# A change to a kernel

A Trainium2 kernel in raw Bass. Each change is traced through the code before it is run; then its result is given, and at the end why.

## The inputs

From the reference program:

~~~python
kernel_name = 'mk_cond_resid_d1_seqx_r2_73e926'
_drawn_inputs = setup_inputs
def setup_inputs(seed: int=0):
    np.random.seed(seed)
    _w = jnp.asarray
    def _rec_inputs():
        import jax
        import jax.numpy as jnp
        _rk = jax.random.key(seed)
        x = 0.0001044 + 1 * jax.random.normal(jax.random.fold_in(_rk, 1), (16, 512, 512), jnp.float32)
        _lenS = 512 - jax.random.randint(jax.random.fold_in(_rk, 7), (16,), 0, max(1, 512 // 4) + 1, jnp.int32)
        _lenS2 = 512 - jax.random.randint(jax.random.fold_in(_rk, 8), (16,), 0, max(1, 512 // 4) + 1, jnp.int32)
        cond_1024 = 0.00141218 + 0.997886 * jax.random.normal(jax.random.fold_in(_rk, 11), (16, 512), jnp.float32)
        return (x, cond_1024)
    x, cond_1024 = _rec_inputs()
    def _L0_cond_setup():
        import jax, jax.numpy as jnp
        import numpy as np
        B, T, C = (64, 256, 512)
        key = jax.random.key(seed)
        ks = jax.random.split(key, 17)
        s_in = 1.0 / np.sqrt(C)
        def lin(kw, kb, fan_in):
            s = 1.0 / np.sqrt(fan_in)
            W = jax.random.uniform(kw, (C, fan_in), jnp.float32, -s, s)
            b = jax.random.uniform(kb, (C,), jnp.float32, -s, s)
            return (W, b)
        Wxz, bxz = lin(ks[0], ks[1], C)
        Whz, bhz = lin(ks[2], ks[3], C)
        Wxr, bxr = lin(ks[4], ks[5], C)
        Whr, bhr = lin(ks[6], ks[7], C)
        Wxh, bxh = lin(ks[8], ks[9], C)
        Whh, bhh = lin(ks[10], ks[11], C)
        Whq, bhq = lin(ks[12], ks[13], C)
        X = jax.random.normal(ks[14], (B, T, C), jnp.float32)
        h0 = jax.random.normal(ks[15], (B, C), jnp.float32)
        return {'X': X, 'h0': h0, 'Wxz': Wxz, 'bxz': bxz, 'Whz': Whz, 'bhz': bhz, 'Wxr': Wxr, 'bxr': bxr, 'Whr': Whr, 'bhr': bhr, 'Wxh': Wxh, 'bxh': bxh, 'Whh': Whh, 'bhh': bhh, 'Whq': Whq, 'bhq': bhq}
    _L0_cond_all = _L0_cond_setup()
    _L0_cond_in = {k: v for k, v in _L0_cond_all.items() if k in ('Wxz', 'bxz', 'Whz', 'bhz', 'Wxr', 'bxr', 'Whr', 'bhr', 'Wxh', 'bxh', 'Whh', 'bhh', 'Whq', 'bhq')}
    del _L0_cond_all
    return {'x': x, 'cond_1024': cond_1024, 'L0_cond_Wxz': _L0_cond_in['Wxz'], 'L0_cond_bxz': _L0_cond_in['bxz'], 'L0_cond_Whz': _L0_cond_in['Whz'], 'L0_cond_bhz': _L0_cond_in['bhz'], 'L0_cond_Wxr': _L0_cond_in['Wxr'], 'L0_cond_bxr': _L0_cond_in['bxr'], 'L0_cond_Whr': _L0_cond_in['Whr'], 'L0_cond_bhr': _L0_cond_in['bhr'], 'L0_cond_Wxh': _L0_cond_in['Wxh'], 'L0_cond_bxh': _L0_cond_in['bxh'], 'L0_cond_Whh': _L0_cond_in['Whh'], 'L0_cond_bhh': _L0_cond_in['bhh'], 'L0_cond_Whq': _L0_cond_in['Whq'], 'L0_cond_bhq': _L0_cond_in['bhq']}
def setup_inputs(seed=0):
    import zlib
    import numpy as np
    out = dict(_drawn_inputs(seed))
    spreads = {}
    factors = {'cond_1024': 3.353,
     'L0_cond_bxz': 22.801,
     'L0_cond_Whz': 4.098,
     'L0_cond_bhz': 24.378,
     'L0_cond_Wxr': 8.0,
     'L0_cond_bxr': 200.0,
     'L0_cond_Whr': 8.0,
     'L0_cond_bhr': 200.0,
     'L0_cond_bxh': 4.701,
     'L0_cond_bhh': 4.614}
    for name, (base, spread) in spreads.items():
        noise = np.random.default_rng([zlib.crc32(name.encode()), seed]).standard_normal(out[name].shape)
        drawn = base * np.exp(spread * noise) if base else spread * noise
        out[name] = jnp.asarray(drawn.astype(out[name].dtype))
    for name, factor in factors.items():
        out[name] = (out[name] * factor).astype(out[name].dtype)
    return out
~~~

## The kernel

This version passes the check below. Lines that stand in the diff are not repeated here, as marked.

~~~python
from contextlib import ExitStack
import concourse.bass as bass
from concourse import mybir
F32 = mybir.dt.float32
ALU = mybir.AluOpType
ACT = mybir.ActivationFunctionType
P = 128
G = 4
Q = 32
B = 16
C = G * P
R, Z, H = range(3)
PARTS = [(0, 1), (1, 2), (2, 4)]
N = len(PARTS)
def gru(nc, x_t, x_res, h0, w_x, w_h, w_q, b_gate, b_out, out):
# ... lines 16 to 40 stand in the diff
        pre_t = [sb(f"pre_t{g}", [P, G, Q]) for g in range(3)]
        r_gate = sb("r_gate", [P, G, B])
        z_gate = sb("z_gate", [P, G, B])
        z_not = sb("z_not", [P, G, B])
# ... lines 45 to 58 stand in the diff
        bias_loaded = sem("bias_loaded")
# ... lines 60 to 66 stand in the diff
        xr_used = sem("xr_used")
        s1_ready = sem("s1_ready")
        s2_ready = sem("s2_ready")
        s4_ready = sem("s4_ready")
        s3_ready = sem("s3_ready")
        xb_loaded = sem("xb_loaded")
        xb_used = sem("xb_used")
        p1_done = sem("p1_done")
        p56_done = sem("p56_done")
# ... lines 76 to 85 stand in the diff
        stored = [sem("stored0"), sem("stored1")]
        pre_done = [sem("r_pre_done"), sem("z_pre_done"), sem("h_pre_done")]
        r_turned = [sem(f"r_turned{h}") for h in range(N)]
        z_turned = sem("z_turned")
        h_turned = [sem(f"h_turned{h}") for h in range(N)]
        r_ready = [sem(f"r_ready{h}") for h in range(N)]
        z_ready = sem("z_ready")
        cand_ready = [sem(f"cand_ready{h}") for h in range(N)]
        reset_ready = [sem(f"reset_ready{h}") for h in range(N)]
# ... lines 95 to 104 stand in the diff
        def turn_loop(eng, turn):
            turn(0, first=True, last=False)
            with eng.Fori(1, turns - 1) as i:
                turn(i, first=False, last=False)
            turn(turns - 1, first=False, last=True)
        @block.sync
        def _(sp):
# ... lines 112 to 202 stand in the diff
                if first and c == 0:
                    pe.wait_ge(wh_loaded[g], 16)
                for m in range(G):
                    for h, (a, _) in enumerate(PARTS):
                        if m == a and g == R:
                            pe.wait_ge(state_ready[h], t + 1)
                        if m == a and g == H:
                            pe.wait_ge(reset_ready[h], t + 1)
                    if g == H:
                        of = reset_state[:, m, B:2 * B] if s == 0 else reset_state[:, m, :]
                    else:
# ... lines 214 to 338 stand in the diff
                        act.wait_ge(r_turned[h], t + 1)
                        nc.scalar.activation(r_gate[:, a:b], pre_t[R][:, a:b, mine], ACT.Sigmoid
                                             ).then_inc(r_ready[h], 1)
# ... lines 342 to 388 stand in the diff
                nc.vector.tensor_tensor(fresh[:, a:b], z_not[:, a:b], cand[:, a:b], ALU.mult
                                        ).then_inc(fresh_ready[h], 1)
            def renew(t, h, new):
                a, b = PARTS[h]
                dve.wait_ge(fresh_ready[h], t + 1)
                nc.vector.tensor_tensor(new[:, a:b], fresh[:, a:b], kept[:, a:b], ALU.add
                                        ).then_inc(state_ready[h], 1)
            def turn(i, first, last):
                for c in range(4):
# ... lines 398 to 409 stand in the diff
                    for h, (a, b) in enumerate(PARTS):
                        dve.wait_ge(r_ready[h], t + 1)
                        nc.vector.tensor_tensor(reset_state[:, a:b, B:2 * B], r_gate[:, a:b], old[:, a:b], ALU.mult
# ... lines 413 to 420 stand in the diff
                    for h in range(N):
                        turn_pre(H, par, PARTS[h], h_turned[h])
                    take_fresh(t, 0)
                    take_fresh(t, 1)
                    renew(t, 0, new)
                    take_fresh(t, 2)
                    renew(t, 1, new)
                    renew(t, 2, new)
# ... lines 429 to 443 stand in the diff
            turn_loop(dve, turn)
            add_y(pairs - 1, 1, turns)
_W = "L0_cond_"
def kernel(**inputs):
    import numpy as _np
    import concourse.bacc as _bacc
    from concourse import mybir as _mybir
    from concourse.bass_utils import run_bass_kernel_spmd as _run
    x = _np.asarray(inputs["x"])
    batch, steps, chans = x.shape
    pairs = steps // 2
    def by_block(v):
        return v.reshape(*v.shape[:-1], G, Q, G).swapaxes(-1, -2).reshape(v.shape)
    def weight(name, blocked):
        w = _np.asarray(inputs[_W + name]).T.reshape(P, G, C)
# ... lines 459 to 477 stand in the diff
    for name, v in data.items():
        v = _np.ascontiguousarray(v)
# ... lines 480 to 486 stand in the diff
    return _np.ascontiguousarray(y.transpose(3, 0, 2, 1, 4)).reshape(batch, steps, chans)
~~~

## The check

Each version is built for the chip and then run in the instruction-level simulator with its race detector on. The run must end, and the outputs must be finite and agree with the reference within bounds. A version can fail by a data race, a semaphore race, a deadlock, NaN or inf, wrong values, a read of memory that it has not written, or a refusal by the build. The simulator fills memory that was never written with NaN and refuses most reads of bytes that still belong to an earlier tile. The race detector takes semaphore waits and drains, with what follows from them, as order. Queue order serves between TensorE's matmuls and transposes, except in the row-tile case below; on another engine it does not order a compute instruction's write after an earlier compute instruction's read, whatever the distance. It also counts as data races, when nothing orders them, two engines on one PSUM bank and 32-partition quadrant, reads included; two matmuls from different row tiles of one tiling mode into one bank and quadrant; and two Pool instructions in which different Q7 cores both read or both write the same 16 partitions, the cores being counted from each operand's start partition. A wait on an engine's compute instruction covers its earlier compute instructions. Most reads of SBUF or PSUM bytes last written under another tensor's name are refused, padding included.

## Change 1, to the kernel above

~~~diff
--- before.py
+++ after.py
@@ -16,25 +16,27 @@
     turns = x_t.shape[0]
     pairs = 2 * turns
     half = G // 2
+    W = P + P // 2
+    CW = G * W
     with ExitStack() as ctx:
         def sb(name, shape):
             return ctx.enter_context(nc.sbuf_tensor(name, shape, F32))
-        def bank(name):
-            return ctx.enter_context(nc.psum_tensor(name, [P, 512], F32))
+        def bank(name, banks=1):
+            return ctx.enter_context(nc.psum_tensor(name, [P, 512 * banks], F32))
         def sem(name):
             return ctx.enter_context(nc.semaphore(name))
-        wx = [sb(f"wx{g}", [P, G, C]) for g in range(3)]
+        wx = [sb(f"wx_{n}", [P, G, CW]) for n in "vu"]
         wh = [sb(f"wh{g}", [P, G, C]) for g in range(3)]
         wq = sb("wq", [P, G, C])
-        w_sum = [sb(f"t{n}", [P, half, C]) for n in range(1, 5)]
-        bias_in = sb("bias_in", [P, 2, 3, P])
-        bias_rows = sb("bias_rows", [P, 3, P])
+        w_sum = [sb(f"t{n}", [P, half, CW]) for n in range(1, 5)]
+        bias_in = sb("bias_in", [P, 2, 2, W])
+        bias_rows = sb("bias_rows", [P, 2, W])
         bias_out = sb("bias_out", [P, P])
         xr = sb("xr", [P, 2, G, Q])
-        x_b = sb("x_b", [P, G, Q])
+        x_b1 = sb("x_b1", [P, half, Q])
         x_sum = {n: sb(f"s{n}", [P, half, Q]) for n in range(1, 5)}
-        p16 = sb("p16", [P, P])
-        p167 = sb("p167", [P, P])
+        p16 = sb("p16", [P, W])
+        p167 = sb("p167", [P, W])
         y_io = sb("y_io", [P, 2, P])
         states = sb("states", [P, 2, G, 3 * B])
         reset_state = sb("reset_state", [P, G, 2 * B])
@@ -45,14 +47,13 @@
         cand = sb("cand", [P, G, B])
         kept = sb("kept", [P, G, B])
         fresh = sb("fresh", [P, G, B])
-        rh_bank = [bank(f"rh_bank{a}") for a in range(2)]
-        z_bank = [bank(f"z_bank{a}") for a in range(2)]
+        gates = [bank(f"gates{a}", 2) for a in range(2)]
         y_bank = bank("y_bank")
         p16_bank = bank("p16_bank")
         p5_bank = bank("p5_bank")
         p7_bank = bank("p7_bank")
         zeroed = sem("zeroed")
-        wx_loaded = [sem(f"wx_loaded{g}") for g in range(3)]
+        wx_loaded = [sem("wv_loaded"), sem("wu_loaded")]
         wh_loaded = [sem(f"wh_loaded{g}") for g in range(3)]
         wq_loaded = sem("wq_loaded")
         t_ready = [sem(f"t{n}_ready") for n in range(1, 5)]
@@ -60,7 +61,7 @@
         bias_ready = sem("bias_ready")
         h0_loaded = sem("h0_loaded")
         banks_primed = sem("banks_primed")
-        r_filled = sem("r_filled")
+        u_filled = sem("u_filled")
         p5_filled = sem("p5_filled")
         y_filled = sem("y_filled")
         xr_loaded = sem("xr_loaded")
@@ -76,10 +77,10 @@
         p7_done = sem("p7_done")
         p16_copied = sem("p16_copied")
         p167_ready = sem("p167_ready")
-        za_put = sem("za_put")
-        ha_put = sem("ha_put")
-        zb_put = sem("zb_put")
-        hb_put = sem("hb_put")
+        va_put = sem("va_put")
+        ua_put = sem("ua_put")
+        vb_put = sem("vb_put")
+        ub_put = sem("ub_put")
         y_loaded = [sem("y_loaded0"), sem("y_loaded1")]
         y_projected = sem("y_projected")
         y_added = sem("y_added")
@@ -95,10 +96,23 @@
         fresh_ready = [sem(f"fresh_ready{h}") for h in range(N)]
         state_ready = [sem(f"state_ready{h}") for h in range(N)]
         block = ctx.enter_context(nc.Block())
+        Z_AT = 512 - P
+        R_AT = (512, 512 + W)
+        H_AT = 512 + P // 2
         def flat(t):
             return t.rearrange("p m b -> p (m b)")
-        def gate_bank(g, par):
-            return z_bank[par][:, 0:P] if g == Z else rh_bank[par][:, (0 if g == R else P):(P if g == R else 2 * P)]
+        def v_cols(par):
+            return gates[par][:, Z_AT:Z_AT + W]
+        def u_cols(par):
+            return gates[par][:, H_AT:H_AT + W]
+        def gate_rows(g, par, rows):
+            if g == R:
+                return gates[par][rows, 512:512 + 2 * W].rearrange("p (a c) -> p a c", a=2)[:, :, 0:P // 2]
+            at = Z_AT if g == Z else H_AT
+            return gates[par][rows, at:at + P]
+        def gate_part(g, par, a, b):
+            at = R_AT[a // half] - (a // half) * (P // 2) if g == R else Z_AT if g == Z else H_AT
+            return gates[par][:, at + Q * a:at + Q * b]
         def state_before(c):
             par, s = divmod(c, 2)
             return states[:, 1 - par, :, 2 * B:3 * B] if s == 0 else states[:, par, :, B:2 * B]
@@ -112,91 +126,93 @@
             def load_xr(n):
                 sp.dma_start(xr[:], x_t[n]).then_inc(xr_loaded, 16)
             def load_xb(n):
-                sp.dma_start(x_b[:], x_t[n][:, 1]).then_inc(xb_loaded, 16)
+                sp.dma_start(x_b1[:], x_t[n][:, 1, half:G]).then_inc(xb_loaded, 16)
             def load_res(k, par):
                 sp.dma_start(y_io[:, par], x_res[k]).then_inc(y_loaded[par], 16)
+            def store(k, par):
+                sp.wait_ge(y_added, k + 1)
+                sp.dma_start(out[k], y_io[:, par]).then_inc(stored[par], 16)
             def turn(i, first, last):
                 if not last:
                     sp.wait_ge(xr_used, i + 1)
                     sp.wait_ge(s3_ready, i + 1)
                     load_xr(i + 1)
                 for par in range(2):
-                    k = 2 * i + par
                     if par == 1 and not last:
                         sp.wait_ge(xb_used, i + 1)
                         load_xb(i + 1)
-                    if not (first and par == 0):
-                        sp.wait_ge(y_added, k)
-                        sp.dma_start(out[k - 1], y_io[:, 1 - par]).then_inc(stored[1 - par], 16)
-                        if not (last and par == 1):
-                            sp.wait_ge(stored[1 - par], 16 * (i + par))
-                            load_res(k + 1, 1 - par)
+                    if not first:
+                        store(2 * i - 2 + par, par)
+                        sp.wait_ge(stored[par], 16 * i)
+                        load_res(2 * i + par, par)
             load_xr(0)
-            load_xb(0)
-            for g in (Z, H):
-                sp.dma_start(wx[g][:], w_x[g]).then_inc(wx_loaded[g], 16)
+            sp.dma_start(wx[0][:], w_x[0]).then_inc(wx_loaded[0], 16)
             sp.dma_start(bias_in[:], b_gate).then_inc(bias_loaded, 16)
-            sp.dma_start(wx[R][:], w_x[R]).then_inc(wx_loaded[R], 16)
+            sp.dma_start(wx[1][:], w_x[1]).then_inc(wx_loaded[1], 16)
             sp.wait_ge(zeroed, 2)
             sp.dma_start(states[:, 1, :, 2 * B:3 * B], h0).then_inc(h0_loaded, 16)
             for g in range(3):
                 sp.dma_start(wh[g][:], w_h[g]).then_inc(wh_loaded[g], 16)
+            load_xb(0)
             sp.dma_start(bias_out[:], b_out).then_inc(wq_loaded, 16)
             sp.dma_start(wq[:], w_q).then_inc(wq_loaded, 16)
             load_res(0, 0)
             load_res(1, 1)
             turn_loop(sp, turn)
-            sp.wait_ge(y_added, pairs)
-            sp.dma_start(out[pairs - 1], y_io[:, 1]).then_inc(stored[1], 16)
+            for par in range(2):
+                store(pairs - 2 + par, par)
             for par in range(2):
                 sp.wait_ge(stored[par], 16 * turns)
         @block.gpsimd
         def _(pool):
-            def sums(n, first=False):
-                x_a0, x_a1, x_b0, x_b1 = xr[:, 0, 0:half], xr[:, 0, half:G], xr[:, 1, 0:half], xr[:, 1, half:G]
+            def sums_12(n):
                 pool.wait_ge(xr_loaded, 16 * (n + 1))
-                nc.gpsimd.tensor_tensor(x_sum[1][:], x_b0, x_b1, ALU.add).then_inc(s1_ready, 1)
+                nc.gpsimd.tensor_tensor(x_sum[1][:], xr[:, 1, 0:half], xr[:, 1, half:G], ALU.add).then_inc(s1_ready, 1)
                 pool.wait_ge(s1_ready, n + 1)
-                nc.gpsimd.tensor_tensor(x_sum[2][:], x_sum[1][:], x_a0, ALU.subtract).then_inc(s2_ready, 1)
+                nc.gpsimd.tensor_tensor(x_sum[2][:], x_sum[1][:], xr[:, 0, 0:half], ALU.subtract).then_inc(s2_ready, 1)
+            def sum_4(n):
                 pool.wait_ge(s2_ready, n + 1)
-                nc.gpsimd.tensor_tensor(x_sum[4][:], x_a1, x_sum[2][:], ALU.subtract).then_inc(s4_ready, 1)
-                if not first:
-                    pool.wait_ge(p7_done, n)
-                nc.gpsimd.tensor_tensor(x_sum[3][:], x_a0, x_b0, ALU.subtract).then_inc(s3_ready, 1)
+                nc.gpsimd.tensor_tensor(x_sum[4][:], xr[:, 0, half:G], x_sum[2][:], ALU.subtract).then_inc(s4_ready, 1)
+            def sum_3():
+                nc.gpsimd.tensor_tensor(x_sum[3][:], xr[:, 0, 0:half], xr[:, 1, 0:half], ALU.subtract
+                                        ).then_inc(s3_ready, 1)
             def turn(i, first, last):
                 if not last:
-                    sums(i + 1)
+                    pool.wait_ge(state_ready[N - 1], 4 * i + 3)
+                    sums_12(i + 1)
+                    pool.wait_ge(state_ready[N - 1], 4 * i + 4)
+                    sum_4(i + 1)
+                    pool.wait_ge(p7_done, i + 1)
+                    sum_3()
             nc.gpsimd.memset(states[:], 0.0).then_inc(zeroed, 1)
             nc.gpsimd.memset(reset_state[:], 0.0).then_inc(zeroed, 1)
-            sums(0, first=True)
-            pool.wait_ge(wx_loaded[H], 16)
-            nc.gpsimd.tensor_tensor(w_sum[2][:], wx[H][:, half:G], wx[H][:, 0:half], ALU.subtract
+            sums_12(0)
+            sum_3()
+            pool.wait_ge(wx_loaded[1], 16)
+            nc.gpsimd.tensor_tensor(w_sum[2][:], wx[1][:, half:G], wx[1][:, 0:half], ALU.subtract
                                     ).then_inc(t_ready[2], 1)
+            pool.wait_ge(t_ready[1], 1)
+            nc.gpsimd.tensor_tensor(w_sum[3][:], wx[0][:, half:G], w_sum[1][:], ALU.subtract).then_inc(t_ready[3], 1)
             turn_loop(pool, turn)
         @block.tensor
         def _(pe):
-            def project_r(par, first, end):
-                of = xr[:, 0] if par == 0 else x_b
+            ALL, WIDE, NARROW = (0, W), (0, P), (P, W)
+            def products(to, at, of, w, m, cols, start=False, stop=False):
+                a, b = cols
+                for j in range(G):
+                    mm = nc.tensor.matmul(to[Q * j:Q * (j + 1), at + a:at + b], of[:, m, :], w[:, m, W * j + a:W * j + b],
+                                          start=start, stop=stop, skip_group_check=True)
+                return mm
+            def project_y(k, par, first, end):
+                if first == 0:
+                    pe.wait_ge(y_filled, k + 1)
                 for m in range(first, end):
-                    for j in range(G):
-                        mm = nc.tensor.matmul(rh_bank[par][Q * j:Q * (j + 1), 0:P], of[:, m, :],
-                                              wx[R][:, m, P * j:P * (j + 1)], start=False, stop=(m == G - 1),
-                                              skip_group_check=True)
-                return mm
-            def product(to, of, w, first=0, end=half, start=False):
-                for m in range(first, end):
-                    for j in range(G):
-                        mm = nc.tensor.matmul(to[Q * j:Q * (j + 1)], of[:, m, :], w[:, m, P * j:P * (j + 1)],
-                                              start=start and m == 0, stop=(m == half - 1), skip_group_check=True)
-                return mm
-            def project_y(k, par):
-                pe.wait_ge(y_filled, k + 1)
-                for m in range(G):
                     for j in range(G):
                         mm = nc.tensor.matmul(y_bank[Q * j:Q * (j + 1), 0:P], states[:, par, m, B:3 * B],
                                               wq[:, m, P * j:P * (j + 1)], start=False, stop=(m == G - 1),
                                               skip_group_check=True)
-                mm.then_inc(y_projected, 1)
+                if end == G:
+                    mm.then_inc(y_projected, 1)
             def recur(g, i, c, first=False):
                 t = 4 * i + c
                 par, s = divmod(c, 2)
@@ -214,125 +230,145 @@
                         of = state_before(c)[:, m] if s == 0 else states[:, par, m, 0:2 * B]
                     rows = B if s == 0 else 2 * B
                     for j in range(G):
-                        mm = nc.tensor.matmul(gate_bank(g, par)[Q * j:Q * j + rows], of,
-                                              wh[g][:, m, P * j:P * (j + 1)], start=False, stop=(m == G - 1),
-                                              skip_group_check=True)
+                        w = wh[g][:, m, P * j:P * (j + 1)]
+                        if g == R:
+                            w = w.rearrange("p (a c) -> p a c", a=2)
+                        mm = nc.tensor.matmul(gate_rows(g, par, slice(Q * j, Q * j + rows)), of, w, start=False,
+                                              stop=(m == G - 1), skip_group_check=True)
                 mm.then_inc(pre_done[g], 1)
-            def p1():
-                product(p16_bank[:, 0:P], xr[:, 0, 0:half], wx[Z][:, 0:half], start=True).then_inc(p1_done, 1)
-            def p6(first, end):
-                product(p16_bank[:, 0:P], x_sum[2], w_sum[1], first, end)
-            def p5():
-                product(p5_bank[:, 0:P], x_sum[1], w_sum[0]).then_inc(p56_done, 1)
-            def p7():
-                product(p7_bank[:, 0:P], x_sum[3], w_sum[2], start=True).then_inc(p7_done, 1)
-            def p2():
-                product(gate_bank(Z, 0), xr[:, 0, half:G], wx[Z][:, half:G])
-            def p3():
-                product(gate_bank(H, 0), x_sum[4], wx[H][:, half:G]).then_inc(xr_used, 1)
-            def p4():
-                product(gate_bank(Z, 1), x_b[:, half:G], w_sum[3]).then_inc(xb_used, 1)
+            def p1(m, cols):
+                return products(p16_bank, 0, xr[:, 0, 0:half], wx[0][:, 0:half], m, cols,
+                                start=(m == 0 and cols[0] == 0), stop=(m == half - 1))
+            def p6(m, cols):
+                return products(p16_bank, 0, x_sum[2], w_sum[1], m, cols, stop=(m == half - 1))
+            def p5(m):
+                return products(p5_bank, 0, x_sum[1], w_sum[0], m, ALL, stop=(m == half - 1))
+            def p7(m, cols):
+                return products(p7_bank, 0, x_sum[3], w_sum[2], m, cols, start=(m == 0 and cols[0] == 0),
+                                stop=(m == half - 1))
+            def p2(m, cols):
+                return products(gates[0], Z_AT, xr[:, 0, half:G], wx[0][:, half:G], m, cols)
+            def p3(m):
+                return products(gates[0], H_AT, x_sum[4], wx[1][:, half:G], m, ALL)
+            def p4(m, cols):
+                return products(gates[1], Z_AT, x_b1, w_sum[3], m, cols)
             def turn(i, first, last):
                 recur(R, i, 0, first)
                 recur(Z, i, 0, first)
-                pe.wait_ge(r_filled, 2 * i + 2)
-                pe.wait_ge(xb_loaded, 16 * (i + 1))
-                project_r(1, 0, 1)
+                if not first:
+                    pe.wait_ge(s3_ready, i + 1)
+                    p7(0, WIDE)
                 recur(H, i, 0, first)
                 if first:
+                    pe.wait_ge(t_ready[1], 1)
+                    for m in range(half):
+                        p6(m, ALL)
+                    pe.wait_ge(p5_filled, 1)
+                    for m in range(half):
+                        mm = p5(m)
+                    mm.then_inc(p56_done, 1)
+                    pe.wait_ge(s3_ready, 1)
                     pe.wait_ge(t_ready[2], 1)
-                pe.wait_ge(s3_ready, i + 1)
-                p7()
+                    p7(0, WIDE)
+                p7(0, NARROW)
+                p7(1, ALL).then_inc(p7_done, 1)
                 if not first:
-                    project_y(2 * i - 1, 1)
+                    project_y(2 * i - 1, 1, 0, G)
                 recur(R, i, 1)
                 recur(Z, i, 1)
-                pe.wait_ge(hb_put, i + 1)
-                project_r(1, 1, 2)
+                if not last:
+                    pe.wait_ge(xr_loaded, 16 * (i + 2))
+                    if first:
+                        pe.wait_ge(p16_copied, 1)
+                    p1(0, WIDE)
                 recur(H, i, 1)
-                project_r(1, 2, G)
+                if not last:
+                    p1(0, NARROW)
+                    p1(1, ALL).then_inc(p1_done, 1)
+                pe.wait_ge(xb_loaded, 16 * (i + 1))
                 if first:
                     pe.wait_ge(t_ready[3], 1)
-                pe.wait_ge(zb_put, i + 1)
-                p4()
-                if not last:
-                    pe.wait_ge(xr_loaded, 16 * (i + 2))
-                    p1()
+                pe.wait_ge(vb_put, i + 1)
+                for m in range(half):
+                    for cols in (WIDE, NARROW):
+                        mm = p4(m, cols)
+                mm.then_inc(xb_used, 1)
+                if not last:
+                    pe.wait_ge(p5_filled, i + 2)
+                    p5(0)
                 recur(R, i, 2)
                 recur(Z, i, 2)
                 if not last:
                     pe.wait_ge(s2_ready, i + 2)
-                    pe.wait_ge(za_put, i + 2)
-                    p6(0, 1)
+                    pe.wait_ge(va_put, i + 2)
+                    p6(0, WIDE)
                 recur(H, i, 2)
                 if not last:
-                    p6(1, half)
-                    pe.wait_ge(p5_filled, i + 2)
-                    p5()
+                    p6(0, NARROW)
+                    p6(1, ALL)
+                    p5(1).then_inc(p56_done, 1)
                 if first:
                     pe.wait_ge(wq_loaded, 2 * 16)
-                project_y(2 * i, 0)
+                project_y(2 * i, 0, 0, G if last else G - 1)
                 recur(R, i, 3)
                 recur(Z, i, 3)
                 if not last:
-                    pe.wait_ge(r_filled, 2 * i + 3)
-                    pe.wait_ge(ha_put, i + 2)
-                    project_r(0, 0, 1)
+                    p2(0, WIDE)
                 recur(H, i, 3)
                 if not last:
-                    project_r(0, 1, G)
-                    p2()
-                    pe.wait_ge(s4_ready, i + 2)
-                    p3()
+                    project_y(2 * i, 0, G - 1, G)
+                    pe.wait_ge(ua_put, i + 2)
+                    p2(0, NARROW)
+                    for cols in (WIDE, NARROW):
+                        p2(1, cols)
+                    pe.wait_ge(s4_ready, i + 1)
+                    for m in range(half):
+                        mm = p3(m)
+                    mm.then_inc(xr_used, 1)
             pe.wait_ge(zeroed, 2)
+            zeros = reset_state[:, 0, :], flat(reset_state[:])
             for j in range(G):
                 rows = slice(Q * j, Q * (j + 1))
-                for to in (*rh_bank, *z_bank, y_bank, p5_bank):
-                    nc.tensor.matmul(to[rows, 0:P], reset_state[:, 0, :], flat(reset_state[:]), start=True, stop=True)
-                for to in rh_bank:
-                    mm = nc.tensor.matmul(to[rows, P:2 * P], reset_state[:, 0, :], flat(reset_state[:]), start=False,
-                                          stop=True, skip_group_check=True)
+                for to, at in ((gates[0], Z_AT), (gates[0], 512), (gates[1], Z_AT), (gates[1], 512), (y_bank, 0), (p5_bank, 0)):
+                    nc.tensor.matmul(to[rows, at:at + P], *zeros, start=True, stop=True)
+                for to, at in ((gates[0], 512), (gates[1], 512), (p5_bank, 0)):
+                    mm = nc.tensor.matmul(to[rows, at + P:at + 2 * P], *zeros, start=False, stop=True,
+                                          skip_group_check=True)
             mm.then_inc(banks_primed, 1)
             pe.wait_ge(xr_loaded, 16)
-            pe.wait_ge(wx_loaded[Z], 16)
-            p1()
-            pe.wait_ge(za_put, 1)
-            p2()
-            pe.wait_ge(s2_ready, 1)
-            pe.wait_ge(t_ready[1], 1)
-            p6(0, half)
-            pe.wait_ge(p5_filled, 1)
-            p5()
-            pe.wait_ge(ha_put, 1)
-            pe.wait_ge(wx_loaded[R], 16)
-            pe.wait_ge(r_filled, 1)
-            project_r(0, 0, G)
-            pe.wait_ge(s4_ready, 1)
-            p3()
+            pe.wait_ge(wx_loaded[0], 16)
+            for m in range(half):
+                mm = p1(m, ALL)
+            mm.then_inc(p1_done, 1)
+            pe.wait_ge(va_put, 1)
+            pe.wait_ge(u_filled, 1)
+            for m in range(half):
+                for cols in (WIDE, NARROW):
+                    p2(m, cols)
+            pe.wait_ge(wx_loaded[1], 16)
+            for m in range(G):
+                mm = products(gates[0], H_AT, xr[:, 0], wx[1], m, ALL)
+            mm.then_inc(xr_used, 1)
             turn_loop(pe, turn)
             for h in range(N):
                 pe.wait_ge(state_ready[h], 2 * pairs + 1)
-            project_y(pairs - 1, 1)
+            project_y(pairs - 1, 1, 0, G)
         @block.scalar
         def _(act):
-            def fill_r(par):
-                nc.scalar.copy(gate_bank(R, par), bias_rows[:, R]).then_inc(r_filled, 1)
             def fill_p5():
-                nc.scalar.copy(p5_bank[:, 0:P], bias_rows[:, H]).then_inc(p5_filled, 1)
+                nc.scalar.copy(p5_bank[:, 0:W], bias_rows[:, 1]).then_inc(p5_filled, 1)
             def fill_y(k):
                 act.wait_ge(y_added, k)
                 nc.scalar.copy(y_bank[:, 0:P], bias_out[:]).then_inc(y_filled, 1)
             def copy_p16(n):
                 act.wait_ge(p56_done, n + 1)
-                nc.scalar.copy(p16[:], p16_bank[:, 0:P]).then_inc(p16_copied, 1)
+                nc.scalar.copy(p16[:], p16_bank[:, 0:W]).then_inc(p16_copied, 1)
             def turn(i, first, last):
                 for c in range(4):
                     t = 4 * i + c
-                    par, s = divmod(c, 2)
-                    mine = slice(B * s, B * (s + 1))
-                    if c == 2 and not last:
-                        act.wait_ge(hb_put, i + 1)
-                        fill_p5()
+                    mine = slice(B * (c % 2), B * (c % 2 + 1))
+                    if c == 1 and first:
+                        copy_p16(0)
                     elif c == 3 and not last:
                         copy_p16(i + 1)
                     for h, (a, b) in enumerate(PARTS):
@@ -342,47 +378,53 @@
                     act.wait_ge(z_turned, t + 1)
                     nc.scalar.activation(z_not[:], pre_t[Z][:, :, mine], ACT.Sigmoid, scale=-1.0)
                     nc.scalar.activation(z_gate[:], pre_t[Z][:, :, mine], ACT.Sigmoid).then_inc(z_ready, 1)
+                    if c == 0 and not first:
+                        fill_y(2 * i - 1)
+                    elif c == 1 and not last:
+                        act.wait_ge(ub_put, i + 1)
+                        fill_p5()
+                    elif c == 2 and first:
+                        act.wait_ge(wq_loaded, 2 * 16)
+                        nc.scalar.copy(y_bank[:, 0:P], bias_out[:]).then_inc(y_filled, 1)
+                    elif c == 2:
+                        fill_y(2 * i)
+                    elif c == 3 and last:
+                        fill_y(pairs - 1)
                     for h, (a, b) in enumerate(PARTS):
                         act.wait_ge(h_turned[h], t + 1)
                         nc.scalar.activation(cand[:, a:b], pre_t[H][:, a:b, mine], ACT.Tanh
                                              ).then_inc(cand_ready[h], 1)
-                    if s == 1:
-                        if not last:
-                            fill_r(par)
-                        if first and par == 0:
-                            act.wait_ge(wq_loaded, 2 * 16)
-                            nc.scalar.copy(y_bank[:, 0:P], bias_out[:]).then_inc(y_filled, 1)
-                        else:
-                            fill_y(2 * i + par)
             act.wait_ge(bias_ready, 1)
             act.wait_ge(banks_primed, 1)
+            act.wait_ge(va_put, 1)
+            nc.scalar.copy(u_cols(0), bias_rows[:, 1]).then_inc(u_filled, 1)
             fill_p5()
-            fill_r(0)
-            fill_r(1)
-            copy_p16(0)
             turn_loop(act, turn)
         @block.vector
         def _(dve):
             def turn_pre(g, par, part, done):
                 a, b = part
-                nc.vector.transpose(flat(pre_t[g][:, a:b]), gate_bank(g, par)[:, Q * a:Q * b]).then_inc(done, 1)
+                nc.vector.transpose(flat(pre_t[g][:, a:b]), gate_part(g, par, a, b)).then_inc(done, 1)
             def add_y(k, par, loads):
                 dve.wait_ge(y_loaded[par], 16 * loads)
                 dve.wait_ge(y_projected, k + 1)
                 nc.vector.tensor_tensor(y_io[:, par, :], y_bank[:, 0:P], y_io[:, par, :], ALU.add
                                         ).then_inc(y_added, 1)
-            def put_za(n):
+            def put_va(n):
                 dve.wait_ge(p1_done, n + 1)
-                nc.vector.tensor_tensor(gate_bank(Z, 0), p16_bank[:, 0:P], bias_rows[:, Z], ALU.add).then_inc(za_put, 1)
-            def put_ha(n):
+                nc.vector.tensor_tensor(v_cols(0), p16_bank[:, 0:W], bias_rows[:, 0], ALU.add).then_inc(va_put, 1)
+            def put_ua(n):
                 dve.wait_ge(p16_copied, n + 1)
-                nc.vector.tensor_tensor(gate_bank(H, 0), p16[:], p5_bank[:, 0:P], ALU.add).then_inc(ha_put, 1)
-            def put_b(n):
+                nc.vector.tensor_tensor(u_cols(0), p16[:], p5_bank[:, 0:W], ALU.add).then_inc(ua_put, 1)
+            def put_ub(n, first):
+                if first:
+                    dve.wait_ge(p16_copied, 1)
                 dve.wait_ge(p7_done, n + 1)
-                nc.vector.tensor_tensor(p167[:], p16[:], p7_bank[:, 0:P], ALU.add).then_inc(p167_ready, 1)
+                nc.vector.tensor_tensor(p167[:], p16[:], p7_bank[:, 0:W], ALU.add).then_inc(p167_ready, 1)
                 dve.wait_ge(p167_ready, n + 1)
-                nc.vector.tensor_tensor(gate_bank(H, 1), p167[:], p5_bank[:, 0:P], ALU.add).then_inc(hb_put, 1)
-                nc.vector.tensor_tensor(gate_bank(Z, 1), p167[:], bias_rows[:, Z], ALU.add).then_inc(zb_put, 1)
+                nc.vector.tensor_tensor(u_cols(1), p167[:], p5_bank[:, 0:W], ALU.add).then_inc(ub_put, 1)
+            def put_vb():
+                nc.vector.tensor_tensor(v_cols(1), p167[:], bias_rows[:, 0], ALU.add).then_inc(vb_put, 1)
             def take_fresh(t, h):
                 a, b = PARTS[h]
                 dve.wait_ge(cand_ready[h], t + 1)
@@ -398,12 +440,17 @@
                     t = 4 * i + c
                     par, s = divmod(c, 2)
                     old, new = state_before(c), state_before((c + 1) % 4)
-                    if c == 1:
-                        put_b(i)
-                    elif c == 2 and not last:
-                        put_za(i + 1)
+                    if c == 0 and not first:
+                        add_y(2 * i - 2, 0, i)
+                    elif c == 1:
+                        put_ub(i, first)
+                    elif c == 2:
+                        if not last:
+                            put_va(i + 1)
+                        if not first:
+                            add_y(2 * i - 1, 1, i)
                     elif c == 3 and not last:
-                        put_ha(i + 1)
+                        put_ua(i + 1)
                     dve.wait_ge(pre_done[R], t + 1)
                     for h in range(N):
                         turn_pre(R, par, PARTS[h], r_turned[h])
@@ -413,8 +460,10 @@
                                                 ).then_inc(reset_ready[h], 1)
                     dve.wait_ge(pre_done[Z], t + 1)
                     turn_pre(Z, par, (0, G), z_turned)
-                    if s == 1 and not (first and par == 0):
-                        add_y(2 * i + par - 1, 1 - par, i + par)
+                    if c == 1:
+                        put_vb()
+                    elif c == 3 and last:
+                        add_y(pairs - 2, 0, turns)
                     dve.wait_ge(z_ready, t + 1)
                     nc.vector.tensor_tensor(kept[:], z_gate[:], old, ALU.mult)
                     dve.wait_ge(pre_done[H], t + 1)
@@ -429,15 +478,13 @@
             dve.wait_ge(bias_loaded, 16)
             nc.vector.tensor_tensor(bias_rows[:], bias_in[:, 0], bias_in[:, 1], ALU.add).then_inc(bias_ready, 1)
             dve.wait_ge(bias_ready, 1)
-            put_za(0)
-            dve.wait_ge(wx_loaded[H], 16)
-            nc.vector.tensor_tensor(w_sum[0][:], wx[H][:, 0:half], wx[Z][:, 0:half], ALU.subtract
+            dve.wait_ge(banks_primed, 1)
+            put_va(0)
+            dve.wait_ge(wx_loaded[1], 16)
+            nc.vector.tensor_tensor(w_sum[0][:], wx[1][:, 0:half], wx[0][:, 0:half], ALU.subtract
                                     ).then_inc(t_ready[0], 1)
             dve.wait_ge(t_ready[0], 1)
-            nc.vector.tensor_tensor(w_sum[1][:], wx[H][:, half:G], w_sum[0][:], ALU.subtract).then_inc(t_ready[1], 1)
-            put_ha(0)
-            dve.wait_ge(t_ready[1], 1)
-            nc.vector.tensor_tensor(w_sum[3][:], wx[Z][:, half:G], w_sum[1][:], ALU.subtract).then_inc(t_ready[3], 1)
+            nc.vector.tensor_tensor(w_sum[1][:], wx[1][:, half:G], w_sum[0][:], ALU.subtract).then_inc(t_ready[1], 1)
             dve.wait_ge(h0_loaded, 16)
             for h in range(N):
                 dve.sem_inc(state_ready[h], 1)
@@ -459,19 +506,24 @@
         return by_block(w) if blocked else w
     def bias(name):
         return _np.asarray(inputs[_W + name])
+    def in_vu(r, z, h):
+        r, z, h = (v.reshape(*v.shape[:-1], G, P) for v in (r, z, h))
+        return _np.concatenate([z, r[..., :P // 2], h, r[..., P // 2:]], axis=-1)
     def in_rows(v):
-        return _np.repeat(v.reshape(G, P), Q, axis=0)
+        return _np.repeat(v.reshape(G, -1), Q, axis=0)
     data = {
         "x_t": x.reshape(batch, pairs // 2, 2, 2, P, G).transpose(1, 4, 2, 5, 3, 0).reshape(pairs // 2, P, 2, G, Q),
         "x_res": x.reshape(batch, pairs, 2, G, P).transpose(1, 3, 2, 0, 4).reshape(pairs, P, P),
         "h0": _np.asarray(inputs["cond_1024"]).T.reshape(P, G, batch),
-        "b_gate": _np.stack([_np.stack([in_rows(by_block(bias(a + g))) for g in "rzh"], axis=1) for a in ("bx", "bh")],
-                            axis=1),
+        "b_gate": _np.stack([in_rows(in_vu(*(by_block(bias(a + g)) for g in "rzh"))).reshape(P, 2, -1)
+                             for a in ("bx", "bh")], axis=1),
         "b_out": in_rows(bias("bhq")),
         "w_q": weight("Whq", False),
     }
+    vu = in_vu(*(weight("Wx" + g, True) for g in "rzh"))
+    for n, part in zip("vu", _np.split(vu, 2, axis=-1)):
+        data["w_x" + n] = part.reshape(P, G, -1)
     for g in "rzh":
-        data["w_x" + g] = weight("Wx" + g, True)
         data["w_h" + g] = weight("Wh" + g, True)
     nc = _bacc.Bacc("TRN2", target_bir_lowering=False, num_devices=1)
     arrays, a = {}, {}
@@ -480,7 +532,7 @@
         arrays[f"in_{name}"] = v
         a[name] = nc.dram_tensor(f"in_{name}", v.shape, _mybir.dt.from_np(v.dtype), kind="ExternalInput").ap()
     out = nc.dram_tensor("out", (pairs, P, P), _mybir.dt.float32, kind="ExternalOutput").ap()
-    gru(nc, a["x_t"], a["x_res"], a["h0"], [a["w_x" + g] for g in "rzh"], [a["w_h" + g] for g in "rzh"], a["w_q"],
+    gru(nc, a["x_t"], a["x_res"], a["h0"], [a["w_x" + n] for n in "vu"], [a["w_h" + g] for g in "rzh"], a["w_q"],
         a["b_gate"], a["b_out"], out)
     r = _run(nc, [arrays], core_ids=[0])
     y = _np.asarray(r.results[0]["out"]).reshape(pairs, G, 2, batch, P)
~~~

### Trace

**Step 1. The hunks in order.**
- Setup: adds `W` = 192 and `CW` = 768. `wx` becomes two [P, 4, 768] tensors, `w_sum` becomes [P, 2, 768], `x_b` shrinks to `x_b1`, `bias_in` and `bias_rows` are regrouped in rows of `W` at the same size, and `p16` and `p167` widen.
- PSUM: `gates0/1` of two banks each replace four one-bank tensors. `y_bank`, `p16_bank`, `p5_bank` and `p7_bank` stay.
- Semaphores: `r_filled` becomes `u_filled`, and the four `put` semaphores are renamed. `wx_loaded` has two entries.
- Helpers: `v_cols`, `u_cols`, `gate_rows` and `gate_part` map gates to columns.
- Sync: new load order, and stores go per parity with `y_added`.
- Pool: `sums` is split into `sums_12`, `sum_4` and `sum_3`. `w_sum[3]` moves here from Vector.
- Tensor: `project_r` goes and R columns ride in the products. The first p6 and p5 move into turn 0. Priming changes.
- Scalar: fills move, and `copy_p16(0)` moves into turn 0.
- Vector: `put_*` widen, and `add_y` is rescheduled.
- Host: packs `[z, r_low, h, r_high]`, giving v and u.

**Step 2. Space and columns.** PSUM takes 2·2 + 4 = 8 banks, exactly the eight present. SBUF: `wx` is 2·4·768·4 = 24576 B, the same as 3·8192 before. `w_sum` grows by 8192 B and the rest is small.

In `gates`, `Z_AT` = 384, so V covers 384..575: Z in 384..511 and low R in 512..575. `H_AT` = 576, so U covers 576..767: H in 576..703 and high R in 704..767. `gate_rows` for R takes 512..895 as two runs of 192 and keeps 64 of each: 512..575 and 704..767. `gate_part` gives 512, 544 and 704 for parts starting at 0, 1 and 2. These agree with the host packing.

**Step 3. Does a matmul cross a bank?** p2 and p4 at 384 use WIDE (384..511) and NARROW (512..575), so each stays in one bank. p3 with ALL covers 576..767, inside bank 1. The p16, p5 and p7 banks use 0..191. The R recurrence writes only bank 1, two runs of 64 matching the rearranged weight. The Trainium skill limits one matmul output to one bank, and that is kept.

**Step 4. Written bits.** Priming starts each gate bank, then writes 640..767 with `start=False` after the start at 512, so all 256 columns have their bits. `p5_bank` gets 0..255. For p1 and p7, `start=(m == 0 and cols[0] == 0)` clears a quadrant once. NARROW at m = 0 then meets clear bits and overwrites, and m = 1 adds. `p6` adds onto p1. Values are sound here.

**Step 5. Counts on the sums.** The prologue calls `sums_12(0)` and `sum_3()`, giving s1 = s2 = s3 = 1 and s4 = 0. Turn i brings s2 and s3 to i+2 and s4 to i+1. PE waits `s4_ready, i + 1` for p3 and `s2_ready, i + 2` for the steady p6, both matching. For i > 0, p7 waits `s3_ready, i + 1`, reached in turn i-1. The last turn computes no sums and PE asks for none.

**Step 6. Reuse of x_sum.** Pool rewrites `x_sum[1]` in turn i after `state_ready[N - 1]` ≥ 4i+3. The initial increment makes that the state after t = 4i+1, whose H recurrence follows p5 and p6 for n = i on PE. `x_sum[3]` waits for `p7_done, i + 1`. Those writes after reads are closed.

**Step 7. Who orders the first p6 after its inputs?** The old prologue had `pe.wait_ge(s2_ready, 1)` and `pe.wait_ge(t_ready[1], 1)` before `p6(0, half)`. The new turn 0 has only `pe.wait_ge(t_ready[1], 1)`, then `p6(m, ALL)`, which reads `x_sum[2]`. Next come `pe.wait_ge(p5_filled, 1)` and `p5(m)`, which reads `x_sum[1]`. Only after both does PE reach `pe.wait_ge(s3_ready, 1)` and `t_ready[2]`.

Pool writes `x_sum[1]` with `s1_ready` and `x_sum[2]` with `s2_ready`. Can another wait carry that order?
- `zeroed` ≥ 2 comes from the two memsets, which Pool issues before `sums_12(0)`, so it covers neither sum.
- `xr_loaded`, `wx_loaded` and `wh_loaded` are DMAs. Sync has waited for at most `zeroed` before the weight loads, and its `s3_ready` wait stands behind them, in its turn 0.
- `va_put`, `bias_ready`, `t_ready[0]` and `t_ready[1]` come from Vector, whose waits up to there are bias, `banks_primed`, `p1_done`, `wx_loaded[1]` and its own `t_ready[0]`.
- `u_filled` and `p5_filled` come from Scalar after `bias_ready`, `banks_primed` and `va_put`.
- `state_ready` is raised after `h0_loaded`, a DMA gated by `zeroed`. `reset_ready` for t = 0 follows `r_ready` and `r_turned`, which rest on PE, Scalar, Vector and the loads and `zeroed` above.

No path from Pool's sums reaches PE before p6 or p5. The later `s3_ready` wait is too late to order reads already issued. The Trainium skill's architecture page says that engines run in parallel and synchronize only through semaphores. Long recurrences make stale data unlikely in time, but they are not an order.

**Step 8. Remaining waits in turn 0.** `copy_p16(0)` at c = 1 waits `p56_done` 1, raised by PE before `recur(R, i, 1)`. Vector's `put_ub` waits `p16_copied` 1 and `p7_done` 1, and both come without needing a later Vector instruction. PE's `p1(0, WIDE)` waits `p16_copied` 1, protecting `p16_bank`. No cycle appears. `w_sum[3]` on Pool waits `t_ready[1]`, and p4 waits `t_ready[3]`.

**Step 9. Gate banks across engines.** `put_ub` and `put_vb` write gates1 at c = 1, while PE recurs in gates0; p4 waits `vb_put`, whose completion covers `put_ub`. `put_va` and `put_ua` write gates0 at c = 2 and 3, while PE is in gates1. PE's p2 WIDE in bank 0 follows `va_put` from c = 2, and NARROW in bank 1 waits `ua_put`. The prologue's Scalar write of `u_cols(0)` waits `va_put`, and PE waits `u_filled`. These close.

**Step 10. Weighing.** Shapes, banks, bits and counts hold, and no deadlock shows. The missing order between Pool's `x_sum[2]` and `x_sum[1]` writes and the first p6 and p5 reads exists on every schedule. The race detector should report it in turn 0. Values would probably be right otherwise, so the forecast is a data race.

Verdict before the run: it fails with a data race (chance of passing: 5 in 100).

### Result

The version failed with a data race.

~~~text
RaceCondition: Single-core race (core 0)
READ(s2) without proper synchronization with prior op WRITE(s2) which is Pool instruction #9, but this READ is only synchronized with Pool instructions through #6.
Prior Instruction I-148 :  PL TensorTensor wait:S[s1_ready]>=1 out=[dt.float32@s2_set:[[64, 128], [1, 64]]] in=[dt.float32@s1_set:[[64, 128], [1, 64]], dt.float32@xr_set:[[256, 128], [1, 64]]] op=AluOpType.subtract  update:S[s2_ready]++1
Current Instruction I-335 :  PE Matmult wait:S[t2_ready]>=1 out=[dt.float32@p16_bank_set:[[512, 32], [1, 192]]] in=[dt.float32@t2_set:[[1536, 128], [1, 192]], dt.float32@s2_set:[[64, 128], [1, 32]]] start_tensor_calc=False stop_tensor_calc=False tile_size=(128, 32) tile_position=(0, 0) 
~~~

## Trying a fix

Step 7 found this: PE I-335 is the first p6 reading s2, Pool #9 (I-148) its unordered writer; #6 is what PE has covered. The same slip stands at the steady `p5(0)`: it reads `x_sum[1]` before PE's `s2_ready, i + 2` wait. Both need sum waits.

~~~diff
--- before.py
+++ after.py
@@ -261,4 +261,5 @@
                 recur(H, i, 0, first)
                 if first:
+                    pe.wait_ge(s2_ready, 1)
                     pe.wait_ge(t_ready[1], 1)
                     for m in range(half):
@@ -296,4 +297,5 @@
                 if not last:
                     pe.wait_ge(p5_filled, i + 2)
+                    pe.wait_ge(s1_ready, i + 2)
                     p5(0)
                 recur(R, i, 2)
~~~

`s2_ready` 1 also covers Pool's earlier `x_sum[1]` write. `s1_ready` reaches i+2 in turn i, after Pool's wait for `state_ready[N - 1]` at 4i+3; the H recurrence of t = 4i+1 behind that state stands before the new wait, so no cycle forms. `load_xr(i + 1)` rests on earlier counts too. Space is unchanged. The remaining risk is another missing order in this large rearrangement that the first race hid; the traced bank handovers look closed. Chance of passing: 86 in 100.

The patched version deadlocked.

~~~text
DeadlockException: Deadlock detected!
simulate(): machine quiescent with 57 timeline(s) still parked — deadlock:
  core 0 I-1389: parked on SemWait { wait: SyncWait { sync_type: semaphore, id: 144, ant_name: Some("r_turned0"), wait_mode: sem_ge_reg, wait_value: None, wait_reg: Some("Activation_tmp_1386") }, receive_overhead_ns: 8 }
  core 0 I-1391: parked on DeviceAcquire { device: Engine { engine: Activation, component: WAIT_STAGE }, role: OTHER, parts: DeviceParts { mask: 65535, mode: 0 } }
  core 0 I-1393: parked on DeviceAcquire { device: Engine { engine: Activation, component: WAIT_STAGE }, role: OTHER, parts: DeviceParts { mask: 65535, mode: 0 } }
  core 0 I-1395: parked on DeviceAcquire { device: Engine { engine: Activation, component: WAIT_STAGE }, role: OTHER, parts: DeviceParts { mask: 65535, mode: 0 } }
[cut]
~~~

### A second try, on top of the first

The data race is gone; a deadlock that it hid now shows. In the printed part, I-1389 is Scalar's wait on `r_turned0` with a register count, so Scalar is in the loop and past turn 0; the I-1391 to I-1395 lines queue behind it. The message is cut, so PE's line is recounted from the code. Turn 0's `put_ua(1)` is the first increment of `ua_put`: the change dropped the prologue's `put_ha(0)` and fills U by `u_filled`. Turn i therefore ends with i+1, yet PE waits for `ua_put, i + 2`, which is 2 in turn 0. PE parks there, so turn 1's R product, Vector's transpose and `r_turned0` never come. The wait must be `i + 1`, which still counts this turn's put. `va_put`, `p5_filled`, `p56_done`, `p16_copied`, `s4_ready` and `xr_used` recount correctly.

~~~diff
--- before.py
+++ after.py
@@ -320,5 +320,5 @@
                 if not last:
                     project_y(2 * i, 0, G - 1, G)
-                    pe.wait_ge(ua_put, i + 2)
+                    pe.wait_ge(ua_put, i + 1)
                     p2(0, NARROW)
                     for cols in (WIDE, NARROW):
~~~

Turn i's `put_ua(i + 1)` brings `ua_put` to i+1, and Vector reaches it after `p16_copied` i+2, which rests on PE's earlier p5. So the wait ends and still holds p2 NARROW and p3 behind the write of U. The next increment follows later PE products, so the count is not raced. No space changes. The risk is a third fault in the steady turns, which neither run has been shown to finish; their other counts and bank handovers recount cleanly. Chance of passing: 88 in 100.

The patched version passed the check.

The last run passed, so the count `i + 1` frees PE. Run 2 shows the race message gone. No run tested the `s1_ready` wait alone, and the patched version was not run on a chip.

The patch cures the faults. `p5(0)` needs its new wait, but the R recurrence of c = 2 stands behind it, so it now also waits for a sum that Pool starts after `state_ready[N - 1]` ≥ 4i+3. Placing `p5(0)` after the existing `s2_ready, i + 2` wait would order its read without holding that recurrence (not run).

## Why change 1 failed

The deciding rule is in the message, and the Trainium skill's architecture page agrees: engines run in parallel and synchronize only through semaphores. Before the change, `pe.wait_ge(s2_ready, 1)` stood ahead of `p6(0, half)` in the prologue and protected these reads. It also covered `x_sum[1]`, since Pool writes that first.

The deadlock follows a second rule: a wait for at least a count ends only if increments that do not themselves rest on that wait can reach the count. Before the change, `put_ha(0)` in the prologue supplied the one that made `i + 2` right.

On a chip nothing forbids `p6` from reading unfinished sums. The recurrences and the Vector weight sums ahead of it make that improbable in time, but not ordered (not run).

The trace in hindsight. Step 7 decided the first result, with the pair the message names.

Step 8's "No cycle appears" is true of the waits it lists, but it left out `ua_put`, on which the first patched version deadlocked. Step 10's "counts hold, and no deadlock shows" is false, and "Values would probably be right otherwise" falls with it. Step 9's orders stand: a count that is too high still orders what follows it, but here it is never reached.

The trace also missed the steady `p5(0)`, which had no wait on Pool's new `x_sum[1]`. The patched version adds `s1_ready, i + 2`; the simulator never reported that read, so it rests on the code.

The first result settles the `x_sum[2]` order only; the second settles that the version as first patched could not end.

To carry over. When a product moves from a prologue into the loop, list the waits that stood before it and find the order that each gave again ahead of the new reads, by the same wait or by another that rests on it; when a prologue increment is removed, recount every wait on that semaphore from turn 0.
